# A change to a kernel

A Trainium2 kernel in raw Bass. Each change is traced through the code before it is run; then its result is given, and at the end why.

## The inputs

From the reference program:

~~~python
kernel_name = 'mk_lm_tower_d1_tok_ids256_r4_e57e85'
~~~

The reference program's inputs, by name, type and shape:

~~~text
x: int32 [32, 128]
fside_BS_continuous_positions: float32 [32, 128]
L0_tok_emb: float32 [64, 64]
L0_tok_locality_shapes: float32 [64, 4]
L0_tok_w1: float32 [128, 64, 7]
L0_tok_b1: float32 [128]
L0_tok_w2: float32 [64, 128, 5]
L0_tok_b2: float32 [64]
L0_tok_w3: float32 [1, 64, 3]
L0_tok_b3: float32 [1]
L0_tok_multiscale_widths: float32 [4]
L0_tok_scale_weights: float32 [4]
L0_attn_Wq: float32 [64, 512]
L0_attn_bq: float32 [512]
L0_attn_Wk: float32 [64, 512]
L0_attn_bk: float32 [512]
L0_attn_Wv: float32 [64, 512]
L0_attn_bv: float32 [512]
L0_attn_Wo: float32 [512, 64]
L0_attn_bo: float32 [64]
L0_ffn_Wq_pk: float32 [64, 512]
L0_ffn_pk_keys: float32 [2, 64, 8, 32]
L0_ffn_Wq: float32 [64, 512]
L0_ffn_keys_table: float32 [32768, 64]
L0_ffn_values_table: float32 [32768, 64]
L0_ffn_Wo: float32 [512, 64]
~~~

## The kernel

This version passes the check below. Parts that the changes do not touch are left out, as marked.

~~~python
import math
from contextlib import ExitStack
import numpy as np
import concourse.bass as bass
from concourse import mybir
F32 = mybir.dt.float32
F16 = mybir.dt.float16
I32 = mybir.dt.int32
U32 = mybir.dt.uint32
ALU = mybir.AluOpType
ACT = mybir.ActivationFunctionType
AX_X = mybir.AxisListType.X
B, S, D = 32, 128, 64
VOCAB = 64
C1, C2 = 128, 64
K1, K2, K3 = 7, 5, 3
NSC = 4
H = 8
LAT = 512
NK, DK = 64, 32
TOP = 16
ROWS = NK * NK
HM = 2
HG = H - HM
TG = 128 // TOP
NT = S // TG
QB = 32 // TG
NG = 8
BLOCKS = NT // NG
NV = ROWS // 128
PV = 4
PARTS = NV // PV
PBUF = 4
EARLY = ((), (0, 1, 2, 3), (4, 5), ())
LATE = (6, 7)
KVW = 2 * D
PHI = (1.0 + math.sqrt(5.0)) / 2.0
PHI_INV = float(np.float32(1.0 / PHI))
PHI_INT = 1618.0
TTT_SCALE = PHI_INT / 8.0
SIN_C = PHI * math.sqrt(2.0) * 51.85
COS_C = math.pi / PHI
ROUND = 12582912.0
TWO_PI = 6.283185
LN_EPS = 1e-5
LOWEST = -3.4e38
MASKED = -3.0e38
PAIRS_OF = [TOP // (a + 1) for a in range(TOP)]
NCAND = sum(PAIRS_OF)
NPICK = -(-NCAND // 4) * 4
HALF_ROWS = float(ROWS // 2)
LAST_RUNS = PAIRS_OF.index(1)
CONSTS = {}
# ... lines 54 to 59 left out
NCONST = _at
def score_slot(h):
    return 4 * (h % 2) + h // 2
def shape_constants():
    c = np.zeros((128, NCONST), np.float32)
    p = np.arange(128)
    def put(name, value):
        a, b = CONSTS[name]
        c[:, a:b] = value
# ... lines 69 to 75 left out
    put("rowno", np.where(own_token, np.tile(np.arange(NV), TG)[None, :], -1))
# ... lines 77 to 82 left out
def build(nc, d):
    ctx = ExitStack()
    with ctx:
        def sb(name, shape, dt=F32):
            return ctx.enter_context(nc.sbuf_tensor(name, shape, dt))
        def sem(name):
            return ctx.enter_context(nc.semaphore(name))
# ... lines 90 to 113 left out
        def const(name, parts=128):
            a, b = CONSTS[name]
            return cst[0:parts, a:b]
        ident = const("ident")
# ... lines 118 to 155 left out
        attn_t = sb("attn_t", [128, H, S])
# ... lines 157 to 175 left out
        number16 = sb("number16", [128, NPICK], F16)
# ... lines 177 to 190 left out
        kv = sb("kv", [128, H, KVW])
        f_kt = wide[0:D, 3, :, :]
# ... lines 193 to 199 left out
        ps = [ctx.enter_context(nc.psum_tensor(f"bank{i}", [128, 512], F32)) for i in range(2)]
        ps_a, ps_b = ps
        ps_s = ctx.enter_context(nc.psum_tensor("scores", [128, H, S], F32))
        ps_t = ctx.enter_context(nc.psum_tensor("turned", [128, H, S], F32))
        ps_kv = ctx.enter_context(nc.psum_tensor("kvsum", [128, H, KVW], F32))
# ... lines 205 to 232 left out
        qkv_done, q_copied, k_copied, v_copied = (
            sem("qkv_done"), sem("q_copied"), sem("k_copied"), sem("v_copied"))
        scores_done, abs_done, scores_used, shifted, exp_done = (
            sem("scores_done"), sem("abs_done"), sem("scores_used"), sem("shifted"), sem("exp_done"))
        prob_set, damp_turn, damp_exp, damp_cos, damp_sin, damped = (
            sem("prob_set"), sem("damp_turn"), sem("damp_exp"), sem("damp_cos"), sem("damp_sin"), sem("damped"))
        turned_done, turned_copied = sem("turned_done"), sem("turned_copied")
# ... lines 240 to 245 left out
        rows_ready, rows_spread = sem("rows_ready"), sem("rows_spread")
        rows_taken = sem("rows_taken")
        landed = [sem(f"landed{g}") for g in range(NG)]
        wmask_set, hot_set, sides_found = sem("wmask_set"), sem("hot_set"), sem("sides_found")
        filled, w_copied = sem("filled"), sem("w_copied")
        last_done, last_copied = sem("last_done"), sem("last_copied")
        table_in = [sem(f"table_in{n}") for n in range(PBUF)]
        table_used = sem("table_used")
        group_used = [sem(f"group_used{g}") for g in range(NG)]
        kept = sem("kept")
        kv_copied = sem("kv_copied")
        fq_done, fq_copied, fk_done, fk_copied = (
            sem("fq_done"), sem("fq_copied"), sem("fk_done"), sem("fk_copied"))
        fsim_done, fsim_used, fshifted, fexp_done, fprob_set = (
            sem("fsim_done"), sem("fsim_used"), sem("fshifted"), sem("fexp_done"), sem("fprob_set"))
# ... lines 261 to 264 left out
        class Steps:
            def __init__(self, eng, own):
                self.eng, self.own, self.n = eng, own, 0
            def finish(self):
                self.settle()
                self.eng.sem_clear(self.own)
                self.n = 0
            def step(self, ins):
                ins.then_inc(self.own, 1)
                self.n += 1
            def settle(self):
                self.eng.wait_ge(self.own, self.n)
            def link(self, ins):
                self.step(ins)
                self.settle()
        weight_loads = [
            (cst[:, :], d["consts"][:, :]), (row_base[:, :], d["row_base"][:, :]),
# ... lines 282 to 296 left out
        N_FIRST = 12
        N_LOADS = 16 * (len(weight_loads) - N_FIRST + len(key_loads))
        def fill_bank(n):
            at = 4 * (n % 2)
            return ps_s[:, at:at + 4, :].rearrange("p a b -> p (a b)")
        block = ctx.enter_context(nc.Block())
        def b_is(b, n):
            return isinstance(b, int) and b == n
        def stages(b):
            return {"search": b < B, "field": b < B - 1, "combine": 1 <= b <= B, "rear": 2 <= b <= B + 1}
        FULL = {"search": True, "field": True, "combine": True, "rear": True}
        LOOP = (2, B - 1)
        def run_slots(eng, slot, loop_end=LOOP[1]):
            for b in range(LOOP[0]):
                slot(b, **stages(b))
            with eng.Fori(LOOP[0], loop_end) as b:
                slot(b, **FULL)
            for b in range(loop_end, B + 2):
                slot(b, **stages(b))
        @block.sync
        def _(sp):
            def load(b):
                sp.dma_start(ids[:, :], d["ids"][bass.ds(b * S, S)].partition_broadcast(VOCAB)).then_inc(ids_in, 16)
                sp.dma_start(pos[:, :], d["pos"][bass.ds(b * S, S)].partition_broadcast(128)).then_inc(pos_in, 16)
            def load_part(n):
                head, part = divmod(n, PARTS)
                table = d["table"][(HG + head) * ROWS:(HG + head + 1) * ROWS, :]
                sp.dma_start(last_table[:, n % PBUF, :, :],
                             table.rearrange("(q v) n -> q v n", v=NV)[:, part * PV:(part + 1) * PV, :]
                             ).then_inc(table_in[n % PBUF], 16)
            def slot(b, search, field, combine, rear):
                if field and not b_is(b, B - 2):
                    sp.wait_ge(onehot_set, b + 2)
                    sp.wait_ge(z_set, b + 2)
                    load(b + 2)
                if combine:
                    for part in range(HM * PARTS):
                        if part >= PBUF or not b_is(b, 1):
                            sp.wait_ge(table_used, HM * PARTS * (b - 1) + part - PBUF + 1)
                        load_part(part)
                if rear:
                    sp.wait_ge(out_set, b - 1)
                    sp.dma_start(d["out"][bass.ds((b - 2) * S, S), :], out_sb[:, :]).then_inc(stored, 16)
# ... lines 340 to 353 left out
        def _(pool):
            own = Steps(pool, pool_step)
            def gather(b, odd, first=False):
                live = rows_live[:, odd, :, :]
                pool.wait_ge(rows_ready, b + 1)
                own.link(pool.tensor_tensor(live, rows_t[:, :, 0:HG],
                                             row_base[:, :].unsqueeze(1).to_broadcast([128, NT, HG]), ALU.add))
                pool.sem_inc(rows_taken, 1)
                for g in range(NG):
                    own.settle()
                    if not first:
                        pool.wait_ge(group_used[g], b)
                    for block in range(g * BLOCKS, (g + 1) * BLOCKS):
                        for h in range(HG):
                            pool.indirect_dma_start(
                                gat[:, block * HG + h, :], None, d["table"][:, :],
                                bass.IndirectOffsetOnAxis(rows_live[:, odd, block, h:h + 1], 0)
                            ).then_inc(landed[g], 16)
# ... lines 372 to 380 left out
        def _(act):
            own = Steps(act, act_step)
            A = nc.scalar.activation
            def gates_and_convolutions(b):
                act.wait_ge(conv1_sum, b + 1)
                A(conv1[:, K2 // 2:K2 // 2 + S], ps_conv1, ACT.Gelu, bias=b1[:, 0:1]).then_inc(conv1_act, 1)
                act.wait_ge(conv2_sum, b + 1)
                A(conv2[:, K3 // 2:K3 // 2 + S], ps_conv2, ACT.Gelu, bias=b2[:, 0:1]).then_inc(conv2_act, 1)
                act.wait_ge(conv3_sum, b + 1)
                A(ECTX, ps_conv3, ACT.Exp, scale=-1.0, bias=neg_b3[:, 0:1]).then_inc(gate_exp, 1)
            def wave_of(b):
                act.wait_ge(turn_set, b + 1)
                A(wave[:, :, :], turn[:, :, :], ACT.Sin, scale=TWO_PI).then_inc(wave_done, 1)
            def gauss_of(b):
                act.wait_ge(looked_up, b + 1)
                own.step(A(EAMP, looked[:, D + 2:D + 3], ACT.Exp, scale=-1.0))
                act.wait_ge(z_set, b + 1)
                own.link(A(gauss[:, :, :], z[:, :, :], ACT.Square))
                A(gauss[:, :, :], gauss[:, :, :], ACT.Exp, scale=-0.5).then_inc(gauss_done, 1)
            def deviation(b, n):
                act.wait_ge(var_set, 2 * b + n + 1)
                A(SD, VAR, ACT.Sqrt, scale=1.0 / D, bias=const("lneps")).then_inc(sd_done, 1)
            def keep_projections(b):
                act.wait_ge(qkv_done, b + 1)
                A(qt[:, :, :], ps_q, ACT.Copy).then_inc(q_copied, 1)
                A(kt[:, :, :], ps_k, ACT.Copy).then_inc(k_copied, 1)
                A(vt[:, :], ps_v, ACT.Copy).then_inc(v_copied, 1)
            def keep_scores(b):
                act.wait_ge(scores_done, b + 1)
                A(big_a[:, :, :], ps_s[:, :, :], ACT.Abs, scale=TTT_SCALE).then_inc(abs_done, 1)
            def keep_sums(r):
                act.wait_ge(group_used[NG - 1], r + 1)
                A(kv[:, 0:HG, :], ps_kv[:, 0:HG, :], ACT.Copy).then_inc(kv_copied, 1)
            def keep_w(b, m):
                if m > 0:
                    act.wait_ge(last_done, HM * b + m)
                for n in range(NT // 2):
                    act.wait_ge(filled, NT // 2 * (HM * b + m) + n + 1)
                    A(wide_w[:, :, n * 2 * TG:(n + 1) * 2 * TG].rearrange("p v t -> p t v"),
                      fill_bank(n).rearrange("p (t v) -> p t v", v=NV), ACT.Copy).then_inc(w_copied, 1)
            def keep_last(b):
                act.wait_ge(last_done, HM * (b + 1))
                A(kv[:, HG:H, :], ps_last, ACT.Copy).then_inc(last_copied, 1)
            def slot(b, search, field, combine, rear):
                r = b - 2
                if field:
                    gates_and_convolutions(b + 1)
                if search:
                    act.wait_ge(shifted, b + 1)
                    A(big_a[:, :, :], big_d[:, :, :], ACT.Exp).then_inc(exp_done, 1)
                if search:
                    act.wait_ge(prob_set, b + 1)
                    own.link(A(big_c[:, :, :], big_a[:, :, :], ACT.Square))
                    A(big_c[:, :, :], big_c[:, :, :], ACT.Exp, scale=-1.0 / PHI).then_inc(damp_exp, 1)
                    act.wait_ge(damp_turn, b + 1)
                    A(big_b[:, :, :], big_b[:, :, :], ACT.Sin, scale=TWO_PI).then_inc(damp_sin, 1)
                    A(big_d[:, :, :], big_a[:, :, :], ACT.Sin, scale=-COS_C, bias=const("halfpi")).then_inc(damp_cos, 1)
                if rear:
                    keep_sums(r)
                    act.wait_ge(fk_done, r + 1)
                    if search:
                        act.wait_ge(damp_turn, b + 1)
                    A(f_kt, ps_t[0:D, :, :], ACT.Copy).then_inc(fk_copied, 1)
                if search:
                    act.wait_ge(turned_done, b + 1)
                    A(attn_t[:, :, :], ps_t[:, :, :], ACT.Copy).then_inc(turned_copied, 1)
                    act.wait_ge(ctx_done, b + 1)
                    A(ctx_t[:, :, :], ps_ctx, ACT.Copy).then_inc(ctx_copied, 1)
                if field:
                    wave_of(b + 1)
                if search:
                    deviation(b, 1)
                    act.wait_ge(pkq_done, b + 1)
                    A(ctx_t[:, :, :], ps_ctx, ACT.Copy).then_inc(pkq_copied, 1)
                if rear:
                    act.wait_ge(fshifted, r + 1)
                    A(f_b[:, :, :], f_a[:, :, :], ACT.Exp).then_inc(fexp_done, 1)
                if field:
                    gauss_of(b + 1)
                if rear:
                    act.wait_ge(fturned_done, r + 1)
                    A(f_t[:, :, :], ps_t[:, :, :], ACT.Copy).then_inc(fturned_copied, 1)
                    act.wait_ge(fctx_done, r + 1)
                    A(f_ctx[:, :, :], ps_ctx, ACT.Copy).then_inc(fctx_copied, 1)
                if combine:
                    keep_w(b - 1, 0)
                if field and not b_is(b, 0):
                    deviation(b + 1, 0)
                if search:
                    act.wait_ge(best_found, b + 1)
                    A(picks, best_nof[:, :, :].unsqueeze(3).to_broadcast([128, H, TOP, NPICK]),
                      ACT.Copy).then_inc(best_spread, 1)
                    act.wait_ge(best_shifted, b + 1)
                    A(weight[:, :, :], weight[:, :, :], ACT.Exp).then_inc(best_exp, 1)
                if combine:
                    keep_w(b - 1, 1)
                if b_is(b, 0):
                    deviation(b + 1, 0)
                if field:
                    keep_projections(b + 1)
                if combine:
                    keep_last(b - 1)
                if field:
                    keep_scores(b + 1)
                if own.n:
                    own.finish()
            for dst, src in weight_loads[1:N_FIRST:2]:
                act.dma_start(dst, src).then_inc(loaded, 16)
            act.wait_ge(loaded, 16 * N_FIRST)
            act.wait_ge(ready, 2)
            gates_and_convolutions(0)
            wave_of(0)
            gauss_of(0)
            deviation(0, 0)
            keep_projections(0)
            keep_scores(0)
# ... lines 497 to 499 left out
        def _(dve):
            own = Steps(dve, dve_step)
            step, settle, link = own.step, own.settle, own.link
            V = nc.vector
            def over_keys(x):
                return x.unsqueeze(2).to_broadcast([128, H, S])
            def normalise(src, n, b):
                link(V.tensor_reduce(SUM, src, AX_X, ALU.add))
                link(V.tensor_scalar(MEAN, SUM, 1.0 / D, None, ALU.mult))
                link(V.tensor_scalar(xc[:, :], src, MEAN, None, ALU.subtract))
                link(V.tensor_tensor(sq[:, :], xc[:, :], xc[:, :], ALU.mult))
                V.tensor_reduce(VAR, sq[:, :], AX_X, ALU.add).then_inc(var_set, 1)
                dve.wait_ge(sd_done, 2 * b + n + 1)
                step(V.reciprocal(RS, SD))
                link(V.tensor_scalar(VAR, VAR, 1.0 / D, LN_EPS, ALU.mult, ALU.add))
                link(V.tensor_scalar(NEWT, RS, RS, VAR, ALU.mult, ALU.mult))
                link(V.tensor_scalar(NEWT, NEWT, -0.5, 1.5, ALU.mult, ALU.add))
                V.tensor_scalar(xn[:, 0:D], xc[:, :], RS, NEWT, ALU.mult, ALU.mult).then_inc(xn_set, 1)
            def best16(groups, values, spare, out, numbers):
                for u in groups:
                    step(V.max(out[:, u, 0:8], values[:, u, :]))
                settle()
                for u in groups:
                    step(V.max_index(numbers[:, u, 0:8], out[:, u, 0:8], values[:, u, :]))
                    step(V.match_replace(spare[:, u, :], out[:, u, 0:8], values[:, u, :], LOWEST))
                settle()
                for u in groups:
                    step(V.max(out[:, u, 8:16], spare[:, u, :]))
                settle()
                for u in groups:
                    step(V.max_index(numbers[:, u, 8:16], out[:, u, 8:16], spare[:, u, :]))
                settle()
            def one_hot(b):
                dve.wait_ge(ids_in, 16 * (b + 1))
                V.tensor_scalar(onehot[:, K1 // 2:K1 // 2 + S], ids[:, :], const("vocab", VOCAB), None,
                                ALU.is_equal).then_inc(onehot_set, 1)
            def field_turns(b):
# ... lines 537 to 543 left out
                step(V.tensor_scalar(PHASE, looked[:, D + 3:D + 4], 0.5, 0.25, ALU.mult, ALU.add))
                settle()
                step(V.reciprocal(rwidth[:, :], width[:, :]))
                dve.wait_ge(pos_in, 16 * (b + 1))
                step(V.tensor_scalar(xd[:, :], pos[:, :], CENTER, None, ALU.subtract))
                settle()
                for s in range(NSC):
                    step(V.tensor_scalar(turn[:, s, :], xd[:, :], rwidth[:, s:s + 1], 16.0, ALU.mult, ALU.min))
                settle()
                V.tensor_scalar(z[:, :, :], turn[:, :, :], -16.0, None, ALU.max).then_inc(z_set, 1)
                dve.wait_ge(z_set, b + 1)
# ... lines 555 to 573 left out
            def first_norm(b):
                dve.wait_ge(field_done, b + 1)
                link(V.tensor_copy(h1[:, :], ps_field))
                normalise(h1[:, :], 0, b)
            def keep_xt(b):
                dve.wait_ge(xt_done, 2 * b + 1)
                V.tensor_copy(xt[0:D, :], ps_xt[0:D, :]).then_inc(xt_copied, 1)
            def floors(b):
                dve.wait_ge(abs_done, b + 1)
                link(V.tensor_copy(big_i[:, :, :], big_a[:, :, :]))
                link(V.tensor_tensor(big_b[:, :, :], big_i[:, :, :], big_a[:, :, :], ALU.is_gt))
                link(V.tensor_tensor(big_c[:, :, :], big_i[:, :, :], big_b[:, :, :], ALU.subtract))
            def lattice_weights(b):
                link(V.tensor_scalar(big_i[:, :, :], big_c[:, :, :], 1.0 / 3.0, 0.25, ALU.mult, ALU.add))
                link(V.scalar_tensor_tensor(big_b[:, :, :], big_i[:, :, :], 3.0, big_c[:, :, :],
                                            ALU.mult, ALU.is_equal))
                link(V.tensor_scalar(big_b[:, :, :], big_b[:, :, :], PHI_INV - 1.0, 1.0, ALU.mult, ALU.add))
                V.scalar_tensor_tensor(big_c[:, :, :], ps_s[:, :, :], 0.125, big_b[:, :, :],
                                       ALU.mult, ALU.mult).then_inc(scores_used, 1)
                dve.wait_ge(scores_used, b + 1)
                link(V.tensor_reduce(hstat[:, 0, :], big_c[:, :, :], AX_X, ALU.max))
                V.tensor_tensor(big_d[:, :, :], big_c[:, :, :], over_keys(hstat[:, 0, :]),
                                ALU.subtract).then_inc(shifted, 1)
                dve.wait_ge(exp_done, b + 1)
                link(V.tensor_reduce(hstat[:, 1, :], big_a[:, :, :], AX_X, ALU.add))
                link(V.reciprocal(hstat[:, 2, :], hstat[:, 1, :]))
                V.tensor_tensor(big_a[:, :, :], big_a[:, :, :], over_keys(hstat[:, 2, :]),
                                ALU.mult).then_inc(prob_set, 1)
                dve.wait_ge(prob_set, b + 1)
                link(V.tensor_scalar(big_b[:, :, :], big_a[:, :, :], SIN_C / (2 * math.pi), None, ALU.mult))
                link(V.tensor_scalar(big_i[:, :, :].bitcast(F32), big_b[:, :, :], ROUND, -ROUND, ALU.add, ALU.add))
                V.tensor_tensor(big_b[:, :, :], big_b[:, :, :], big_i[:, :, :].bitcast(F32),
                                ALU.subtract).then_inc(damp_turn, 1)
            def damp(b):
                dve.wait_ge(damp_exp, b + 1)
                dve.wait_ge(damp_sin, b + 1)
                link(V.tensor_tensor(big_b[:, :, :], big_b[:, :, :], big_c[:, :, :], ALU.mult))
                dve.wait_ge(damp_cos, b + 1)
                link(V.tensor_tensor(big_b[:, :, :], big_b[:, :, :], big_d[:, :, :], ALU.add))
                V.tensor_tensor(big_a[:, :, :], big_a[:, :, :], big_b[:, :, :], ALU.mult).then_inc(damped, 1)
            def second_norm(b):
                dve.wait_ge(out_done, b + 1)
                link(V.tensor_tensor(h2[:, :], h1[:, :], ps_out, ALU.add))
                normalise(h2[:, :], 1, b)
                dve.wait_ge(xt_done, 2 * b + 2)
                V.tensor_copy(xt2[:, :], ps_xt[0:D, :]).then_inc(xt_copied, 1)
            sims = big_b[:, :, :].rearrange("p h s -> p (h s)").rearrange("p (u k) -> p u k", k=NK)
            spare = big_c[:, :, :].rearrange("p h s -> p (h s)").rearrange("p (u k) -> p u k", k=NK)
            def best_of_sides(b):
                dve.wait_ge(sim_done, b + 1)
                V.tensor_copy(big_b[:, :, :], ps_s[:, :, :]).then_inc(sims_copied, 1)
                settle()
                dve.wait_ge(sims_copied, b + 1)
                best16(range(2 * H), sims, spare, top, top_no)
                dve.sem_inc(sides_found, 1)
            def best_pairs(b):
                step(V.tensor_copy(top_nof[:, 0:H, :], top_no[:, 0:H, :]))
                step(V.tensor_scalar(top_nof[:, H:2 * H, :], top_no[:, H:2 * H, :], float(NK), -HALF_ROWS,
                                     ALU.mult, ALU.add))
                settle()
                for src, dst in ((top, cand), (top_nof, cand_row)):
                    at = 0
                    for a in range(LAST_RUNS):
                        n = PAIRS_OF[a]
                        step(V.tensor_tensor(dst[:, :, at:at + n], src[:, H:2 * H, 0:n],
                                             src[:, 0:H, a:a + 1].to_broadcast([128, H, n]), ALU.add))
                        at += n
                    n = TOP - LAST_RUNS
                    step(V.tensor_tensor(dst[:, :, at:at + n], src[:, 0:H, LAST_RUNS:TOP],
                                         src[:, H:2 * H, 0:1].to_broadcast([128, H, n]), ALU.add))
                settle()
                best16(range(H), cand, cand2, best, best_no)
                V.tensor_copy(best_nof[:, :, :], best_no[:, :, :]).then_inc(best_found, 1)
                V.tensor_tensor(weight[:, :, :], best[:, :, :], best[:, :, 0:1].to_broadcast([128, H, TOP]),
                                ALU.subtract).then_inc(best_shifted, 1)
            def spread(src, dst):
                return V.tensor_tensor(dst.rearrange("p (h t r) -> p h t r", h=H, t=TG),
                                       src[:, :, :].unsqueeze(2).to_broadcast([128, H, TG, TOP]),
                                       const("placeof").unsqueeze(1).unsqueeze(3).to_broadcast([128, H, TG, TOP]),
                                       ALU.mult)
            def pick_rows(b):
                flat = picks.rearrange("p h r c -> p (h r) c")
                dve.wait_ge(best_spread, b + 1)
                link(V.tensor_tensor(flat, flat, number16[:, :].unsqueeze(1).to_broadcast([128, H * TOP, NPICK]),
                                     ALU.is_equal))
                link(V.tensor_tensor(picks, picks, cand_row[:, :, :].unsqueeze(2).to_broadcast([128, H, TOP, NPICK]),
                                     ALU.mult))
            def row_numbers(b):
                flat = picks.rearrange("p h r c -> p (h r) c")
                for n in (NPICK // 2, NPICK // 4):
                    link(V.tensor_tensor(flat[:, :, 0:n], flat[:, :, 0:n], flat[:, :, n:2 * n], ALU.add))
                with nc.allow_low_precision("a sum of one number and zeros"):
                    link(V.tensor_reduce(row_no[:, :, :].rearrange("p h r -> p (h r)"), flat[:, :, 0:NPICK // 4],
                                         AX_X, ALU.add))
                spread(row_no, spread_rows).then_inc(rows_spread, 1)
                dve.wait_ge(best_exp, b + 1)
                link(V.tensor_reduce(hstat[:, 0, :], weight[:, :, :], AX_X, ALU.add))
                link(V.reciprocal(hstat[:, 1, :], hstat[:, 0, :]))
                link(V.tensor_tensor(weight[:, :, :], weight[:, :, :],
                                     hstat[:, 1, :].unsqueeze(2).to_broadcast([128, H, TOP]), ALU.mult))
                spread(weight, spread_weight).then_inc(picks_set, 1)
            def hand_over(b):
                dve.wait_ge(picks_turned, b + 1)
                if not b_is(b, 0):
                    dve.wait_ge(rows_taken, b)
                step(V.tensor_copy(weight_t[:, :, :], ps_w.rearrange("p (h g) -> p g h", h=H)))
                V.tensor_scalar(rows_t[:, :, :], ps_no.rearrange("p (h g) -> p g h", h=H), HALF_ROWS, None,
                                ALU.add).then_inc(rows_ready, 1)
            def weight_masks(b):
                dve.wait_ge(rows_ready, b + 1)
                if not b_is(b, 0):
                    dve.wait_ge(group_used[NG - 1], b)
                for w in range(QB):
                    ins = V.tensor_tensor(
                        wmask[:, :, w * TG:(w + 1) * TG].rearrange("p (q w h) t -> p q w h t", w=QB, h=HG)[:, :, w],
                        weight_t[:, :, 0:HG].rearrange("p (q w) h -> p q w h", w=QB)[:, :, w]
                        .unsqueeze(3).to_broadcast([128, NT // QB, HG, TG]),
                        const("tokenof").unsqueeze(1).unsqueeze(1).to_broadcast([128, NT // QB, HG, TG]),
                        ALU.mult)
                    if w < QB - 1:
                        step(ins)
                ins.then_inc(wmask_set, 1)
            def last_factors(b):
                dve.wait_ge(rows_ready, b + 1)
                link(V.tensor_copy(last_row[:, :, :], rows_t[:, :, HG:H]))
                link(V.tensor_scalar(last_q[:, :, :], last_row[:, :, :], 1.0 / NV, -0.5 + 0.5 / NV, ALU.mult, ALU.add))
                link(V.tensor_scalar(last_q[:, :, :], last_q[:, :, :], ROUND, -ROUND, ALU.add, ALU.add))
                link(V.scalar_tensor_tensor(last_v[:, :, :], last_q[:, :, :], -float(NV), last_row[:, :, :],
                                            ALU.mult, ALU.add))
            def hot_factors(m, blocks):
                for g in blocks:
                    step(V.tensor_scalar(hot_q[:, g, :], const("number"), last_q[:, g, m:m + 1],
                                         weight_t[:, g, HG + m:HG + m + 1], ALU.is_equal, ALU.mult))
                    step(V.tensor_scalar(hot_v[:, g, :], const("rowno"), last_v[:, g, m:m + 1], None,
                                         ALU.is_equal))
            def slot(b, search, field, combine, rear):
                r = b - 2
                if field:
                    one_hot(b + 1)
                if rear:
                    step(V.tensor_copy(h2_2[:, :], h2_1[:, :]))
                    step(V.tensor_copy(xt2_2[:, :], xt2_1[:, :]))
                    settle()
                if combine:
                    step(V.tensor_copy(h2_1[:, :], h2[:, :]))
                    step(V.tensor_copy(xt2_1[:, :], xt2[:, :]))
                if rear or combine:
                    settle()
                    dve.sem_inc(kept, 1)
                if search and rear:
                    dve.wait_ge(last_done, HM * (b - 1))
                if search:
                    floors(b)
                if rear and combine:
                    hand_over(b - 1)
                if search:
                    lattice_weights(b)
                if search:
                    damp(b)
                if combine:
                    weight_masks(b - 1)
                if rear:
                    dve.wait_ge(fq_done, r + 1)
                    V.tensor_scalar(f_qt[:, :, :], ps_s[0:D, :, :], 0.125, None, ALU.mult).then_inc(fq_copied, 1)
                if field:
                    field_turns(b + 1)
                if combine:
                    last_factors(b - 1)
                    hot_factors(0, range(NT // 2))
                if search:
                    second_norm(b)
                if rear:
                    dve.wait_ge(fsim_done, r + 1)
                    V.tensor_tensor(f_b[:, :, :], ps_s[:, :, :],
                                    const("causal").unsqueeze(1).to_broadcast([128, H, S]),
                                    ALU.add).then_inc(fsim_used, 1)
                    dve.wait_ge(fsim_used, r + 1)
                    link(V.tensor_reduce(f_stat[:, 0, :], f_b[:, :, :], AX_X, ALU.max))
                    V.tensor_tensor(f_a[:, :, :], f_b[:, :, :], over_keys(f_stat[:, 0, :]),
                                    ALU.subtract).then_inc(fshifted, 1)
                if combine:
                    hot_factors(0, range(NT // 2, NT))
                    settle()
                    dve.sem_inc(hot_set, 1)
                if search:
                    best_of_sides(b)
                if rear:
                    dve.wait_ge(fexp_done, r + 1)
                    link(V.tensor_reduce(f_stat[:, 1, :], f_b[:, :, :], AX_X, ALU.add))
                    link(V.reciprocal(f_stat[:, 2, :], f_stat[:, 1, :]))
                    V.tensor_tensor(f_a[:, :, :], f_b[:, :, :], over_keys(f_stat[:, 2, :]),
                                    ALU.mult).then_inc(fprob_set, 1)
                if field:
                    field_basis(b + 1)
                if search:
                    best_pairs(b)
                if combine:
                    settle()
                    dve.wait_ge(filled, NT // 2 * (HM * (b - 1) + 1))
                    hot_factors(1, range(NT))
                    settle()
                    dve.sem_inc(hot_set, 1)
                if field and not b_is(b, 0):
                    first_norm(b + 1)
                if search:
                    pick_rows(b)
                if field and not b_is(b, 0):
                    keep_xt(b + 1)
                if search:
                    row_numbers(b)
                if b_is(b, 0):
                    hand_over(b)
                    first_norm(b + 1)
                    keep_xt(b + 1)
                if rear:
                    dve.wait_ge(fout_done, r + 1)
                    dve.wait_ge(stored, 16 * (r + 1))
                    V.tensor_tensor(out_sb[:, :], h2_2[:, :], ps_out, ALU.add).then_inc(out_set, 1)
                    settle()
                    dve.wait_ge(out_set, r + 1)
                own.finish()
            step(V.memset(onehot[:, :], 0.0))
            step(V.memset(conv1[:, :], 0.0))
            step(V.memset(conv2[:, :], 0.0))
            step(V.memset(xn[:, :], 0.0))
            step(V.memset(cand_row[:, :, :], 0.0))
            step(V.memset(wmask[:, :, :], 0.0))
            step(V.memset(xt[D:D + 1, :], 1.0))
# ... lines 802 to 804 left out
            step(V.tensor_tensor(scale_w2[:, :], scale_weight[:, :], scale_weight[:, :], ALU.mult))
            step(V.tensor_copy(number16[:, :], const("number")[:, 0:NPICK]))
            step(V.tensor_copy(blockof16[:, :], const("blockof")))
            V.tensor_scalar(neg_b3[:, :], b3[:, :], -1.0, None, ALU.mult).then_inc(ready, 1)
            settle()
            one_hot(0)
            field_turns(0)
# ... lines 812 to 817 left out
        def _(pe):
            mm = nc.tensor.matmul
            turn_ = nc.tensor.transpose
            def fixed_wait_first():
                pe.wait_ge(ready, 2)
            def convolve(b):
                pe.wait_ge(onehot_set, b + 1)
                for k in range(K1):
                    ins = mm(ps_conv1, w1[:, k, :], onehot[:, k:k + S], start=(k == 0), stop=(k == K1 - 1))
                ins.then_inc(conv1_sum, 1)
                mm(ps_look, onehot[:, K1 // 2:K1 // 2 + S], vocab_rows[:, :], start=True,
                   stop=True).then_inc(lookup_done, 1)
                pe.wait_ge(conv1_act, b + 1)
                for k in range(K2):
                    ins = mm(ps_conv2, w2[:, k, :], conv1[:, k:k + S], start=(k == 0), stop=(k == K2 - 1))
                ins.then_inc(conv2_sum, 1)
                pe.wait_ge(conv2_act, b + 1)
                for k in range(K3):
                    ins = mm(ps_conv3, conv2[:, k:k + S], w3[:, k:k + 1], start=(k == 0), stop=(k == K3 - 1))
                ins.then_inc(conv3_sum, 1)
            def field_product(b):
                pe.wait_ge(amps_set, b + 1)
                mm(ps_field, basis[:, :], amps[:, :], start=True, stop=True).then_inc(field_done, 1)
            def turn_first_norm(b):
                pe.wait_ge(xn_set, 2 * b + 1)
                turn_(ps_xt, xn[:, :], ident).then_inc(xt_done, 1)
            def projections(b):
                pe.wait_ge(xt_copied, 2 * b + 1)
                for c in range(4):
                    mm(ps_q[:, c, :], wq[:, 128 * c:128 * (c + 1)], xt[:, :], start=True, stop=True)
                    mm(ps_k[:, c, :], wk[:, 128 * c:128 * (c + 1)], xt[:, :], start=True, stop=True)
                mm(ps_v, xt[:, :], wv[:, :], start=True, stop=True).then_inc(qkv_done, 1)
            def scores(b):
                pe.wait_ge(q_copied, b + 1)
                pe.wait_ge(k_copied, b + 1)
                for h in range(H):
                    at = D * (h % 2)
                    ins = mm(ps_s[:, score_slot(h), :], qt[at:at + D, h // 2, :], kt[at:at + D, h // 2, :],
                             start=True, stop=True)
                ins.then_inc(scores_done, 1)
            def sum_rows(b, groups):
                for g in groups:
                    pe.wait_ge(landed[g], 16 * BLOCKS * HG * (b + 1))
                    for block in range(g * BLOCKS, (g + 1) * BLOCKS):
                        at = block // QB * 32
                        for h in range(HG):
                            n = block * HG + h
                            ins = mm(ps_kv[at:at + 32, h, :], wmask[:, n, :], gat[:, n, :],
                                     start=(block % QB == 0 and h % 4 == 0),
                                     stop=(block % QB == QB - 1 and h in (3, HG - 1)))
                    ins.then_inc(group_used[g], 1)
            def fill_w(b, m):
                pe.wait_ge(hot_set, HM * b + m + 1)
                for n in range(NT // 2):
                    fixed_wait_first()
                    if n >= 2 or m > 0:
                        pe.wait_ge(w_copied, NT // 2 * (HM * b + m) + n - 1)
                    for g in (2 * n, 2 * n + 1):
                        at = g % 2 * TG * NV
                        ins = mm(fill_bank(n)[:, at:at + TG * NV], hot_q[:, g, :], hot_v[:, g, :],
                                 start=True, stop=True)
                    ins.then_inc(filled, 1)
            def multiply_last(b, m):
                fixed_wait_first()
                pe.wait_ge(w_copied, NT // 2 * (HM * b + m + 1))
                for part in range(PARTS):
                    n = m * PARTS + part
                    fixed_wait_first()
                    pe.wait_ge(table_in[n % PBUF], 16 * (HM * PARTS // PBUF * b + n // PBUF + 1))
                    for v in range(part * PV, (part + 1) * PV):
                        ins = mm(ps_last[:, m, :], wide_w[:, v, :], last_table[:, n % PBUF, v % PV, :],
                                 start=(v == 0), stop=(v == NV - 1))
                    ins.then_inc(table_used, 1)
                pe.wait_ge(table_used, HM * PARTS * b + (m + 1) * PARTS)
                pe.sem_inc(last_done, 1)
            def turn_picks(b):
                fixed_wait_first()
                if not b_is(b, 0):
                    pe.wait_ge(last_copied, b)
                for src, dst, block_of, is_set in (
                        (spread_rows, ps_no, blockof16[:, :], rows_spread),
                        (spread_weight, ps_w, const("blockof"), picks_set)):
                    pe.wait_ge(is_set, b + 1)
                    for h in range(H):
                        ins = mm(dst[:, h * NT:(h + 1) * NT], src[:, h * 128:(h + 1) * 128],
                                 block_of, start=True, stop=True)
                ins.then_inc(picks_turned, 1)
            def turn_keys(r, free, n):
                pe.wait_ge(free, n)
                pe.wait_ge(kv_copied, r + 1)
                for h in range(H):
                    ins = turn_(ps_t[:, h, :], kv[:, h, :], ident)
                ins.then_inc(fk_done, 1)
            def table_queries(r):
                pe.wait_ge(kept, r + 2)
                for h in range(H):
                    ins = mm(ps_s[0:D, h, :], f_wq[:, D * h:D * (h + 1)], xt2_2[:, :], start=True, stop=True)
                ins.then_inc(fq_done, 1)
            def slot(b, search, field, combine, rear):
                r = b - 2
                if field:
                    convolve(b + 1)
                if rear and not search:
                    fixed_wait_first()
                    table_queries(r)
                    sum_rows(r, LATE)
                    turn_keys(r, rows_ready, B)
                elif rear:
                    sum_rows(r, LATE)
                    turn_keys(r, v_copied, b + 1)
                    fixed_wait_first()
                    pe.wait_ge(scores_used, b + 1)
                    table_queries(r)
                if rear:
                    pe.wait_ge(fk_copied, r + 1)
                if search:
                    pe.wait_ge(v_copied, b + 1)
                    pe.wait_ge(damped, b + 1)
                    for h in range(H):
                        ins = turn_(ps_t[:, h, :], big_a[:, score_slot(h), :], ident)
                    ins.then_inc(turned_done, 1)
                    pe.wait_ge(turned_copied, b + 1)
                    for h in range(H):
                        at = D * (h % 2)
                        ins = mm(ps_ctx[at:at + D, h // 2, :], vt[:, D * h:D * (h + 1)], attn_t[:, h, :],
                                 start=True, stop=True)
                    ins.then_inc(ctx_done, 1)
                    if field:
                        pe.wait_ge(looked_up, b + 2)
                    pe.wait_ge(ctx_copied, b + 1)
                    for c in range(4):
                        mm(ps_out, ctx_t[:, c, :], wo[:, c, :], start=(c == 0), stop=False)
                    mm(ps_out, ones[:, :], bo[:, :], start=False, stop=True).then_inc(out_done, 1)
                if rear:
                    pe.wait_ge(fq_copied, r + 1)
                    for h in range(H):
                        ins = mm(ps_s[:, h, :], f_qt[:, h, :], f_kt[:, h, :], start=True, stop=True)
                    ins.then_inc(fsim_done, 1)
                if combine:
                    pe.wait_ge(wmask_set, b)
                    sum_rows(b - 1, EARLY[0])
                if search:
                    pe.wait_ge(xn_set, 2 * b + 2)
                    turn_(ps_xt, xn[:, :], ident).then_inc(xt_done, 1)
                    pe.wait_ge(xt_copied, 2 * b + 2)
                    for c in range(4):
                        ins = mm(ps_ctx[:, c, :], f_wpk[:, 128 * c:128 * (c + 1)], xt2[:, :], start=True, stop=True)
                    ins.then_inc(pkq_done, 1)
                    pe.wait_ge(pkq_copied, b + 1)
                    if rear:
                        pe.wait_ge(fsim_used, r + 1)
                    else:
                        pe.wait_ge(scores_used, b + 1)
                    for c in range(4):
                        ins = mm(ps_s[:, 2 * c:2 * c + 2, :].rearrange("p a b -> p (a b)"), ctx_t[:, c, :],
                                 pkbd[:, c, :], start=True, stop=True)
                    ins.then_inc(sim_done, 1)
                if combine:
                    sum_rows(b - 1, EARLY[1])
                if rear:
                    pe.wait_ge(fprob_set, r + 1)
                    for h in range(H):
                        ins = turn_(ps_t[:, h, :], f_a[:, h, :], ident)
                    ins.then_inc(fturned_done, 1)
                    pe.wait_ge(fturned_copied, r + 1)
                    for h in range(H):
                        at = D * (h % 2)
                        ins = mm(ps_ctx[at:at + D, h // 2, :], kv[:, h, D:KVW], f_t[:, h, :], start=True, stop=True)
                    ins.then_inc(fctx_done, 1)
                if combine:
                    if search:
                        pe.wait_ge(sides_found, b + 1)
                    if rear:
                        pe.wait_ge(fsim_used, r + 1)
                    fill_w(b - 1, 0)
                if field:
                    field_product(b + 1)
                if combine:
                    multiply_last(b - 1, 0)
                    fill_w(b - 1, 1)
                if b_is(b, 0):
                    turn_picks(b)
                if field:
                    turn_first_norm(b + 1)
                    fixed_wait_first()
                    pe.wait_ge(sims_copied, b + 1)
                    if combine:
                        pe.wait_ge(w_copied, NT // 2 * HM * b)
                    projections(b + 1)
                if combine:
                    multiply_last(b - 1, 1)
                    sum_rows(b - 1, EARLY[2])
                if field:
                    scores(b + 1)
                if rear:
                    pe.wait_ge(fctx_copied, r + 1)
                    for c in range(4):
                        ins = mm(ps_out, f_ctx[:, c, :], f_wo[:, c, :], start=(c == 0), stop=(c == 3))
                    ins.then_inc(fout_done, 1)
                if combine:
                    sum_rows(b - 1, EARLY[3])
                if search and not b_is(b, 0):
                    turn_picks(b)
            pe.wait_ge(loaded, 16 * N_FIRST)
# ... lines 1022 to 1029 left out
def kernel(**inputs):
# ... lines 1031 to 1059 left out
    for name, value in layout.items():
        value = np.ascontiguousarray(value)
        arrays[f"in_{name}"] = value
        d[name] = nc.dram_tensor(f"in_{name}", value.shape, mybir.dt.from_np(value.dtype), kind="ExternalInput").ap()
    d["out"] = nc.dram_tensor("out", (B * S, D), F32, kind="ExternalOutput").ap()
# ... lines 1065 to 1068 left out
~~~

## The check

Each version is built for the chip and then run in the instruction-level simulator with its race detector on. The run must end, and the outputs must be finite and agree with the reference within bounds. A version can fail by a data race, a semaphore race, a deadlock, NaN or inf, wrong values, a read of memory that it has not written, or a refusal by the build. The simulator fills memory that was never written with NaN and refuses most reads of bytes that still belong to an earlier tile.

## Change 1, to the kernel above

~~~diff
--- before.py
+++ after.py
@@ -408,9 +408,6 @@
             def keep_scores(b):
                 act.wait_ge(scores_done, b + 1)
                 A(big_a[:, :, :], ps_s[:, :, :], ACT.Abs, scale=TTT_SCALE).then_inc(abs_done, 1)
-            def keep_sums(r):
-                act.wait_ge(group_used[NG - 1], r + 1)
-                A(kv[:, 0:HG, :], ps_kv[:, 0:HG, :], ACT.Copy).then_inc(kv_copied, 1)
             def keep_w(b, m):
                 if m > 0:
                     act.wait_ge(last_done, HM * b + m)
@@ -435,15 +432,15 @@
                     act.wait_ge(damp_turn, b + 1)
                     A(big_b[:, :, :], big_b[:, :, :], ACT.Sin, scale=TWO_PI).then_inc(damp_sin, 1)
                     A(big_d[:, :, :], big_a[:, :, :], ACT.Sin, scale=-COS_C, bias=const("halfpi")).then_inc(damp_cos, 1)
-                if rear:
-                    keep_sums(r)
+                if search:
+                    act.wait_ge(turned_done, b + 1)
+                    A(attn_t[:, :, :], ps_t[:, :, :], ACT.Copy).then_inc(turned_copied, 1)
+                if rear:
                     act.wait_ge(fk_done, r + 1)
                     if search:
                         act.wait_ge(damp_turn, b + 1)
-                    A(f_kt, ps_t[0:D, :, :], ACT.Copy).then_inc(fk_copied, 1)
-                if search:
-                    act.wait_ge(turned_done, b + 1)
-                    A(attn_t[:, :, :], ps_t[:, :, :], ACT.Copy).then_inc(turned_copied, 1)
+                    A(f_kt, ps_kv[0:D, :, :], ACT.Copy).then_inc(fk_copied, 1)
+                if search:
                     act.wait_ge(ctx_done, b + 1)
                     A(ctx_t[:, :, :], ps_ctx, ACT.Copy).then_inc(ctx_copied, 1)
                 if field:
@@ -464,18 +461,16 @@
                     A(f_ctx[:, :, :], ps_ctx, ACT.Copy).then_inc(fctx_copied, 1)
                 if combine:
                     keep_w(b - 1, 0)
-                if field and not b_is(b, 0):
-                    deviation(b + 1, 0)
                 if search:
                     act.wait_ge(best_found, b + 1)
                     A(picks, best_nof[:, :, :].unsqueeze(3).to_broadcast([128, H, TOP, NPICK]),
                       ACT.Copy).then_inc(best_spread, 1)
                     act.wait_ge(best_shifted, b + 1)
                     A(weight[:, :, :], weight[:, :, :], ACT.Exp).then_inc(best_exp, 1)
+                if field:
+                    deviation(b + 1, 0)
                 if combine:
                     keep_w(b - 1, 1)
-                if b_is(b, 0):
-                    deviation(b + 1, 0)
                 if field:
                     keep_projections(b + 1)
                 if combine:
@@ -651,11 +646,13 @@
                                        src[:, :, :].unsqueeze(2).to_broadcast([128, H, TG, TOP]),
                                        const("placeof").unsqueeze(1).unsqueeze(3).to_broadcast([128, H, TG, TOP]),
                                        ALU.mult)
-            def pick_rows(b):
+            def find_picks(b):
                 flat = picks.rearrange("p h r c -> p (h r) c")
                 dve.wait_ge(best_spread, b + 1)
-                link(V.tensor_tensor(flat, flat, number16[:, :].unsqueeze(1).to_broadcast([128, H * TOP, NPICK]),
+                step(V.tensor_tensor(flat, flat, number16[:, :].unsqueeze(1).to_broadcast([128, H * TOP, NPICK]),
                                      ALU.is_equal))
+            def pick_rows(b):
+                settle()
                 link(V.tensor_tensor(picks, picks, cand_row[:, :, :].unsqueeze(2).to_broadcast([128, H, TOP, NPICK]),
                                      ALU.mult))
             def row_numbers(b):
@@ -728,6 +725,9 @@
                     hand_over(b - 1)
                 if search:
                     lattice_weights(b)
+                if rear:
+                    dve.wait_ge(group_used[NG - 1], r + 1)
+                    V.tensor_copy(kv[:, 0:HG, :], ps_kv[:, 0:HG, :]).then_inc(kv_copied, 1)
                 if search:
                     damp(b)
                 if combine:
@@ -768,18 +768,20 @@
                 if search:
                     best_pairs(b)
                 if combine:
-                    settle()
-                    dve.wait_ge(filled, NT // 2 * (HM * (b - 1) + 1))
-                    hot_factors(1, range(NT))
+                    for n in range(NT // 2):
+                        settle()
+                        dve.wait_ge(filled, NT // 2 * HM * (b - 1) + n + 1)
+                        hot_factors(1, (2 * n, 2 * n + 1))
                     settle()
                     dve.sem_inc(hot_set, 1)
                 if field and not b_is(b, 0):
                     first_norm(b + 1)
                 if search:
-                    pick_rows(b)
+                    find_picks(b)
                 if field and not b_is(b, 0):
                     keep_xt(b + 1)
                 if search:
+                    pick_rows(b)
                     row_numbers(b)
                 if b_is(b, 0):
                     hand_over(b)
@@ -902,40 +904,37 @@
                         ins = mm(dst[:, h * NT:(h + 1) * NT], src[:, h * 128:(h + 1) * 128],
                                  block_of, start=True, stop=True)
                 ins.then_inc(picks_turned, 1)
-            def turn_keys(r, free, n):
-                pe.wait_ge(free, n)
+            def turn_keys(r):
                 pe.wait_ge(kv_copied, r + 1)
                 for h in range(H):
-                    ins = turn_(ps_t[:, h, :], kv[:, h, :], ident)
+                    ins = turn_(ps_kv[:, h, :], kv[:, h, :], ident)
                 ins.then_inc(fk_done, 1)
-            def table_queries(r):
-                pe.wait_ge(kept, r + 2)
+            def table_queries(slot_no):
+                pe.wait_ge(kept, slot_no)
                 for h in range(H):
                     ins = mm(ps_s[0:D, h, :], f_wq[:, D * h:D * (h + 1)], xt2_2[:, :], start=True, stop=True)
                 ins.then_inc(fq_done, 1)
             def slot(b, search, field, combine, rear):
                 r = b - 2
+                if search:
+                    pe.wait_ge(v_copied, b + 1)
                 if field:
                     convolve(b + 1)
-                if rear and not search:
+                if rear:
                     fixed_wait_first()
-                    table_queries(r)
+                    if search:
+                        pe.wait_ge(scores_used, b + 1)
+                    table_queries(b)
                     sum_rows(r, LATE)
-                    turn_keys(r, rows_ready, B)
-                elif rear:
-                    sum_rows(r, LATE)
-                    turn_keys(r, v_copied, b + 1)
-                    fixed_wait_first()
-                    pe.wait_ge(scores_used, b + 1)
-                    table_queries(r)
-                if rear:
-                    pe.wait_ge(fk_copied, r + 1)
-                if search:
-                    pe.wait_ge(v_copied, b + 1)
+                if search:
                     pe.wait_ge(damped, b + 1)
                     for h in range(H):
                         ins = turn_(ps_t[:, h, :], big_a[:, score_slot(h), :], ident)
                     ins.then_inc(turned_done, 1)
+                if rear:
+                    fixed_wait_first()
+                    turn_keys(r)
+                if search:
                     pe.wait_ge(turned_copied, b + 1)
                     for h in range(H):
                         at = D * (h % 2)
@@ -950,6 +949,7 @@
                     mm(ps_out, ones[:, :], bo[:, :], start=False, stop=True).then_inc(out_done, 1)
                 if rear:
                     pe.wait_ge(fq_copied, r + 1)
+                    pe.wait_ge(fk_copied, r + 1)
                     for h in range(H):
                         ins = mm(ps_s[:, h, :], f_qt[:, h, :], f_kt[:, h, :], start=True, stop=True)
                     ins.then_inc(fsim_done, 1)
~~~

### Trace

1. The diff in order:
 - ACT: `keep_sums` is removed (wait on `group_used[7]`, copy of `ps_kv[:, 0:HG]` to `kv`, `kv_copied`).
 - ACT slot: the `attn_t` copy moves ahead of the `f_kt` copy, which now reads `ps_kv[0:D]`.
 - ACT slot: `deviation(b + 1, 0)` moves after `best_exp`, for every field slot.
 - DVE: `pick_rows` is split into `find_picks` (step) and `pick_rows` (settle, multiply), with `keep_xt` between.
 - DVE: the `kv[:, 0:HG]` copy and the `kv_copied` increment are placed after `lattice_weights`.
 - DVE: `hot_factors(1, ...)` runs two blocks at a time, each behind a `filled` count.
 - PE: `turn_keys` writes `ps_kv`; its `free` wait is dropped. `table_queries` takes the slot number; the `v_copied` wait goes to the slot head; `turn_keys` follows the `turned` transposes; `fk_copied` is awaited before the field scores.

2. `hot_factors` counts. NT = 128/8 = 16, so `fill_w` increments `filled` 8 times per (b, m). For combine slot b the wait is 16(b-1)+n+1. At b=1 that is 1..8, at b=16 it is 241..248, at b=32 it is 497..504. The n-th increment sits on the last matmul of blocks 2n and 2n+1 for m=0, and those blocks are then overwritten. Could another increment meet the wait early? The increments come from PE in order, and m=1 cannot begin before `hot_set`. The counts are right.

3. `find_picks`. It steps, and `pick_rows` opens with `settle()`. `keep_xt` between them touches `xt` and `ps_xt`, not `picks`. The read of `flat` is behind the settle.

4. `deviation(b + 1, 0)`. It needs `var_set` from DVE's `first_norm(b+1)`, which comes after `best_pairs` and `hot_factors(1)`. Before it, ACT needs `best_found` and `best_shifted`, both from `best_pairs`. `hot_factors(1)` needs `filled` for m=0, which needs `keep_w(b-1, 0)`, earlier on ACT. PE's `fill_w(b-1, 1)` needs `w_copied` from `keep_w(b-1, 1)`, after the deviation; but the deviation depends on `field_product`, placed before `fill_w(b-1, 1)` on PE. In slot 0 DVE reaches `first_norm(1)` after `row_numbers`, which needs `best_exp`, already issued by ACT. No cycle.

5. The new PE order. For slot b with search and rear: `v_copied` b+1 comes from ACT slot b-1 (or the prelude). `table_queries(b)` waits `kept` >= b, the same value as r+2, and `scores_used` b+1, so `ps_s` is free. LATE follows, with `group_used[7]` reaching r+1. DVE copies `kv` after `lattice_weights` and before `damp`; PE waits `damped`, transposes to `ps_t`, then waits `kv_copied`, already behind it on DVE. ACT takes `turned_done`, then `fk_done`, and PE increments them in that order. No cycle here either.

6. `ps_kv` as transpose target: does it destroy sums or clash in a bank? It has 8 x 128 fp32 per partition, 4096 bytes, two banks. PE writes it after `kv_copied`, so DVE's read is over. ACT's read is ended by `fk_copied`, which PE awaits before the field scores; the next `sum_rows(b-1, EARLY[1])` comes after. That sum begins each quadrant with `start` at h=0 and h=4; the Trainium skill's PSUM page says such a matmul clears the bits of the bank in the quadrants it writes, so old transpose bits do no harm. `f_kt` is read by PE only after `fk_copied`. This closes.

7. The removed copy took an ordering with it. `turn_keys` reads all of `kv`: `turn_(ps_kv[:, h, :], kv[:, h, :], ident)` for h = 0..7. HG = 6, so rows h = 6, 7 come from ACT's `keep_last`: `A(kv[:, HG:H, :], ps_last, ACT.Copy).then_inc(last_copied, 1)`. Before the change, `kv_copied` was an ACT increment on an instruction after `keep_last(r)`; ScalarE's queue is strict FIFO, and that increment stood behind the earlier copy. Now DVE increments `kv_copied`, after waiting only for `group_used[NG - 1]`, a PE count. Which other wait puts PE behind `keep_last(r)`?

8. For a middle slot, b = 16, r = 14: `keep_last(14)` runs in ACT slot 15 and makes `last_copied` 15. PE slot 15 ends with `turn_picks(15)`, which waits `last_copied` >= 15. So PE slot 16 reads `kv` after that copy. For b = 2: `turn_picks(1)` waits `last_copied` >= 1, made by `keep_last(0)` in slot 1. For b = 32: `turn_picks(31)` waits 31, which is r+1 for r = 30. These are ordered.

9. The last slot, b = 33, r = 31. `keep_last(31)` runs at the end of ACT slot 32 and makes `last_copied` 32. `turn_picks` is under `if search and not b_is(b, 0)`, and search is b < 32, so slot 32 has none. PE after `multiply_last(31, 1)` in slot 32: `sum_rows(31, EARLY[2])` on `landed`; `fctx_copied` 31, from an ACT copy that precedes `keep_last(31)`; `ps_out` matmuls. PE slot 33: `kept` 33 (DVE), `landed` again, then `kv_copied` 32. None is an ACT increment after `keep_last(31)`.

10. Could DVE carry the order? Between `last_done` 64 and the `kv_copied` increment, DVE in slot 32 waits `fout_done` and `stored`; in slot 33 it does the `h2_2`/`xt2_2` copies, `kept`, then `group_used[7]` 32. `hand_over` needs combine, false at 33. Neither `last_copied` nor any later ACT count appears. ACT's next action in slot 33 is to wait `fk_done`, which is produced by the very transposes in question. So the ACT write of `kv[:, 6:8, :]` and the PE read of it in slot 33 have no ordering path. The left-out PE lines 1022-1029 follow the slot body and precede no printed wait inside it.

11. Timing may well let the copy land first, since LATE sums and the field output lie between, so values could still be right; the race detector is about ordering, not luck. Other buffers: the DVE copy into `kv[:, 0:HG]` follows `group_used[7]`, which PE issues after the previous field context matmuls, so that write is ordered.

12. Forecast: no cycle and no wrong count is found. The single fault is the unordered pair on `kv[:, HG:H, :]` in the last slot, present on every schedule as a missing edge, so a data race is expected to be reported first.

Verdict before the run: it fails with a data race (chance of passing: 9 in 100).

### Result

The version failed with a data race.

~~~text
RaceCondition: Single-core race (core 0)
READ(kv) without proper synchronization with prior op WRITE(kv) which is Activation instruction #1410, but this READ is only synchronized with Activation instructions through #1409.
Prior Instruction I-1991 : ACT Activation wait:S[last_done]>=64 out=[dt.float32@kv_set+768:[[1024, 128], [1, 256]]] in=[dt.float32@turned_set+768:[[1024, 128], [1, 256]], 0, 1, 0] func=ActivationFunctionType.Copy  update:S[last_copied]++1
Current Instruction I-5609 :  PE Matmult out=[dt.float32@kvsum_set+768:[[1024, 128], [1, 128]]] in=[dt.float32@cst_set:[[676, 128], [1, 128]], dt.float32@kv_set+768:[[1024, 128], [1, 128]]] start_tensor_calc=True stop_tensor_calc=True is_transpose=True tile_size=(128, 128) tile_position=(0, 0) 
~~~

## Trying a fix

Step 9 found it. `last_done` >= 64 marks `keep_last(31)`, Activation #1410. Offset 768 = 6 x 128 is the start of `kv` row 6, read by the h = 6 transpose; PE is synchronized only through #1409. `turn_keys` needs `last_copied` >= r + 1.

~~~diff
--- before.py
+++ after.py
@@ -906,4 +906,5 @@
                 ins.then_inc(picks_turned, 1)
             def turn_keys(r):
+                pe.wait_ge(last_copied, r + 1)
                 pe.wait_ge(kv_copied, r + 1)
                 for h in range(H):
~~~

`keep_last(r)` makes `last_copied` r + 1 one slot before `turn_keys(r)`, so all eight `kv` rows are ordered before the transposes and before the later field context products. ACT reaches that increment without needing `fk_done` of the same r, so no cycle arises. In earlier slots `turn_picks` already awaited the same count. The remaining risk is a second fault in the moved `ps_kv` or `f_kt` accesses, whose left-out aliases cannot be checked. Chance of passing: 88 in 100.

The patched version passed the check.

The pass confirms that the one added wait closes the reported pair and shows no further fault under the check; the patched version was not run on a chip. The patch cures the fault and keeps the whole change. For the transposes of slots 2 to 32 its count was already awaited in `turn_picks`; only slot 33 gains order. A `last_copied` wait on DVE before the moved `kv` copy would be another place; that form was not run.

## Why change 1 failed

Engines order only through semaphores: this is the Trainium skill's rule (architecture page), which calls unsynchronised access to the same memory a real hazard. Before the change, `kv_copied` was an ACT increment behind `keep_last(r)` in ACT's queue, so one wait covered both of ACT's copies into `kv`. Whether a chip would read stale bytes depends on timing: not run.

The trace in hindsight. The forecast was right, by the real cause. Steps 7 to 10 decided it, and the message confirms their pair. Step 10's last sentence holds only for the order of the text: no printed line calls PE's `slot`, so the left-out lines 1022-1029 likely call it, and whatever stands before that call runs before the slot's waits. The message settles that those lines add no order for this pair. The pass of the patched version shows that the counts and orders closed in steps 2 to 6 and 11 satisfy the check; that says nothing of the chip. No second fault was named.

To carry over. When a copy and its semaphore increment move to another engine, list every earlier access on the old engine, read or write, that the increment also covered for its waiter, and check each in every slot, the first and last ones included, where guarded stages with substitute waits may be absent.
